# A change to a kernel

A Trainium2 kernel in raw Bass. Each change is traced through the code before it is run; then its result is given, and at the end why.

## The kernel

This version passes the check below. Parts that the changes do not touch are left out, as marked.

~~~python
import concourse.bass as bass
from concourse import mybir
from contextlib import ExitStack, contextmanager
import numpy as np
F32=mybir.dt.float32; F16=mybir.dt.float16; U32=mybir.dt.uint32
ALU=mybir.AluOpType; ACT=mybir.ActivationFunctionType; AX=mybir.AxisListType
NB, NT, KC = 8, 256, 4
DT=0.01; S=1024.0; SW=64.0; US=1.0/(S*SW)
@contextmanager
def cleared(nc, sems):
    yield
    nc.clear_and_free_semaphores(sems)
    nc.all_engine_barrier()
def phase_semaphores(nc, stack):
    own=[]
    stack.enter_context(cleared(nc,own))
    def sem(name):
        own.append(nc.alloc_semaphore(name=name))
        return own[-1]
    return sem
class Chain:
    def __init__(self, eng, sem, base): self.eng, self.sem, self.base, self.n = eng, sem, base, 0
    def did(self, ins):
        self.n += 1; ins.then_inc(self.sem, 1); return self.n
    def after(self, n): self.eng.wait_ge(self.sem, self.base + n)
    def step(self, ins): self.after(self.did(ins))
# ... lines 27 to 29 left out
def consts(nc, K):
    sb=K.sb
    K.ident=sb('ident',[128,128]); K.tri=sb('tri',[128,128]); K.ones=sb('ones',[128,128]); K.iota8=sb('iota8',[128,8])
    s=K.sem('s_consts')
    with nc.Block() as b:
        @b.gpsimd
        def _(e):
            G=nc.gpsimd
            G.memset(K.ident[:],0.0).then_inc(s,1)
            G.memset(K.tri[:],1.0).then_inc(s,1)
            G.memset(K.ones[:],1.0).then_inc(s,1)
            G.iota(K.iota8[:],pattern=[[1,8]],base=0,channel_multiplier=0,allow_small_or_imprecise_dtypes=True).then_inc(s,1)
# ... lines 42 to 48 stand in the diff
        NP=4
        x=side.rearrange('p (i n) -> p i n',n=512); wqk=sb('a_wqk',[128,2,2,64]); wv=sb('a_wv',[128,2,16]); wor=sb('a_wor',[128,16,256]); wos=sb('a_wos',[128,256]); pc=sb('a_pc',[128,4])
        cm=sb('a_cm',[128,4,512]); CB=sb('a_CB',[128,512]); warm=sb('a_warm',[128,8])
        QA=sb('a_QA',[128,2,512]); KA=sb('a_KA',[128,2,512]); QM=sb('a_QM',[128,512]); V4=sb('a_V4',[128,2,4,2,64]); NM=sb('a_NM',[128,4,128])
        PT=sb('a_PT',[128,4,2,512]); CS=sb('a_CS',[128,2,512]); RS=sb('a_RS',[128,2,512]); RV=sb('a_RV',[128,512]); CT=sb('a_CT',[128,2,512])
        ps=[c.enter_context(nc.psum_tensor(f'a_ps{i}',[128,512],F32)) for i in range(8)]
        psE=ps[0:2]; psX=ps[2:4]; psP,psC,psN,psV=ps[4:8]
        s_w=sem('a_w'); s_cm=sem('a_cm'); s_xp=[sem(f'a_x{i}') for i in range(NP)]; s_p=sem('a_p'); s_qk=sem('a_qk'); s_vt=sem('a_vt'); s_v4=sem('a_v4'); s_z=sem('a_z'); s_wos=sem('a_wos'); s_wr=sem('a_wsum'); s_m=sem('a_m')
        s_X=sem('a_X'); s_mx=sem('a_mx'); s_nt=sem('a_nt'); s_qm=sem('a_qm'); s_L=sem('a_L'); s_e=sem('a_e'); s_c=sem('a_c'); s_cs=sem('a_cs'); s_rs=[sem(f'a_rs{i}') for i in range(2)]; s_rc=sem('a_rc'); s_rv=sem('a_rv'); s_ct=sem('a_ct')
        s_o=[sem(f'a_o{i}') for i in range(2)]; s_oc=[sem(f'a_oc{i}') for i in range(2)]
        b_=c.enter_context(nc.Block())
        @b_.sync
        def _(e):
            e.dma_start(x[:,0:4],x_nat[:,0:4]).then_inc(s_xp[0],16)
            for t,d in ((wqk[:],wqk_d),(wv[:],wv_d),(pc[:],pc_d)): e.dma_start(t,d).then_inc(s_w,16)
            for hh in range(2): e.dma_start(cm[hh*64:hh*64+64],cond_row.rearrange('(n h) s -> h n s',h=2)[hh].partition_broadcast(64)).then_inc(s_cm,16)
            for n in range(1,NP): e.dma_start(x[:,4*n:4*n+4],x_nat[:,4*n:4*n+4]).then_inc(s_xp[n],16)
            for o in (0,64): e.dma_start(wor[o:o+16],wo_d).then_inc(s_wos,16)
            e.dma_start(XT[:],xT_d).then_inc(s_res,16)
            for n in range(NP):
                e.wait_ge(s_cs,n+1)
                if n>=2: e.wait_ge(s_rv,n-1)
# ... lines 71 to 76 stand in the diff
        @b_.tensor
        def _(e):
            def proj(n):
# ... lines 80 to 88 left out
            def proj_v(n,kc):
# ... lines 90 to 94 left out
                if kc==3: i.then_inc(s_vt,1)
# ... lines 96 to 121 left out
            def outputs(n):
                e.wait_ge(s_ct,n+1); e.wait_ge(s_e,8*min(n+2,NP)); e.wait_ge(s_mx,8*min(n+3,NP))
                for step in range(4):
# ... lines 125 to 131 stand in the diff
                                j=T.matmul(bank[hh][:,i*256:(i+1)*256],CT[o:o+16,n%2,sc*128:(sc+1)*128],wos[o:o+16,:],start=True,stop=True)
                        else: j=T.matmul(bank[hh][:,:],wos[o:o+16,(step-2)*128:(step-1)*128],CT[o:o+16,n%2,:],start=True,stop=True)
                        j.then_inc(s_o[hh],1)
# ... lines 135 to 137 left out
            for n in range(NP):
                more=n+1<NP
# ... lines 140 to 150 left out
                if more: scan(n+1,2)
                context(n,1)
                scores(n,3)
# ... lines 154 to 161 stand in the diff
            b=2*n+hh; src=((psE,psX)[step%2])[hh]
            if step<2: op(C0T[:,2*step:2*step+2,b*256:(b+1)*256],src[:,:].rearrange('p (h t) -> p h t',h=2)).then_inc(s_oc[hh],1)
            else: op(C0N[:,b*2+step-2,:],src[:,:]).then_inc(s_oc[hh],1)
        @b_.scalar
        def _(e):
            A.activation(warm[:],K.iota8[:],ACT.Exp)
            def evac_v(n):
                e.wait_ge(s_vt,n+1)
                if n>=2: e.wait_ge(s_c,(n-2)*4+4)
                else: e.wait_ge(s_z,3)
                A.activation(V4[:,n%2,:,:,0:16],psV[:,0:128].rearrange('p (k h v) -> p k h v',k=4,h=2),ACT.Copy).then_inc(s_v4,1)
# ... lines 173 to 177 left out
            def evac_c(n):
                e.wait_ge(s_c,n*4+4)
                if n>=2: e.wait_ge(s_ct,n-1); e.wait_ge(s_rs[n%2],n//2*32)
                A.activation(CS[:,n%2,:],psC[:,:],ACT.Copy).then_inc(s_cs,1)
            act=lambda o,i: A.activation(o,i,ACT.Copy)
            evac_v(0)
            for n in range(NP):
                more=n+1<NP
                if n>=1: evac_c(n-1)
# ... lines 187 to 195 stand in the diff
            G.memset(V4[:],1.0).then_inc(s_z,1)
            G.memset(RS[:],1.0).then_inc(s_z,1)
            e.wait_ge(s_wos,32); e.wait_ge(s_z,3)
            for k,j in enumerate((8,4,2,1)):
                for o in (0,64):
                    if k+o>0: e.wait_ge(s_wr,2*k+o//64)
                    dst=wor[o:o+16,0:j,:] if j>1 else wos[o:o+16,:].unsqueeze(1)
                    G.tensor_tensor(dst,wor[o:o+16,0:j,:],wor[o:o+16,j:2*j,:],ALU.add).then_inc(s_wr,1)
            for n in range(NP):
# ... lines 205 to 209 left out
        def _(e):
# ... lines 211 to 230 left out
            def recip(n):
                e.wait_ge(s_rs[n%2],n//2*32+32)
                V.reciprocal(RS[:,n%2,:],RS[:,n%2,:]).then_inc(s_rc,1)
                e.wait_ge(s_rc,n+1)
                if n>=1: e.wait_ge(s_ct,n)
                V.tensor_tensor(RV[:],RS[:,n%2,:],cm[:,n,:],ALU.mult).then_inc(s_rv,1)
            cp=lambda o,i: V.tensor_copy(o,i)
            rows_q(0); rows_k(0)
            for qc in range(4): maximum(0,qc)
            for n in range(NP):
                more=n+1<NP
                if more: rows_q(n+1); rows_k(n+1)
                rows_m(n)
                if more:
                    for qc in range(4):
                        maximum(n+1,qc)
# ... lines 247 to 254 stand in the diff
def route(nc, ch, e, K, L, r, s_d, s_exp):
    V=nc.vector; n=L.shape[1]
    up=lambda a: bc(a[:].unsqueeze(2),[128,n,8])
    io=bc(K.iota8[:].unsqueeze(1),[128,n,8])
    ch.step(V.tensor_reduce(r.mx[:],L,AX.X,ALU.max))
    ch.step(V.tensor_tensor(r.d[:],L,up(r.mx),ALU.subtract))
# ... lines 261 to 263 left out
    ch.step(V.tensor_tensor(r.m[:],r.m[:],io,ALU.add))
    ch.step(V.tensor_reduce(r.idx[:],r.m[:],AX.X,ALU.min))
    ch.step(V.tensor_scalar(r.idx[:],r.idx[:],8.0,None,ALU.add))
    ch.step(V.tensor_tensor(r.oh[:],io,up(r.idx),ALU.is_equal))
    e.wait_ge(s_exp,1)
    ch.step(V.tensor_reduce(r.gate[:],r.ex[:],AX.X,ALU.add))
    ch.step(V.reciprocal(r.gate[:],r.gate[:]))
# ... lines 271 to 282 stand in the diff
        s_w=sem('m_w'); s_wt=[sem(f'm_wt{i}') for i in range(2)]; s_l=sem('m_l'); s_lc=sem('m_lc'); s_lt=sem('m_lt'); s_ch=sem('m_ch'); s_d=sem('m_d'); s_exp=sem('m_exp')
        s_cum=sem('m_cum'); s_idx=sem('m_idx'); s_zero=sem('m_zero'); s_zf=sem('m_zf'); s_sc=sem('m_sc')
        s_up=sem('m_up'); s_silu=sem('m_silu'); s_h=sem('m_h'); s_dn=sem('m_dn'); s_dnc=sem('m_dnc')
        s_xr=sem('m_xr'); s_xt=sem('m_xt'); s_xtc=sem('m_xtc'); s_oe=sem('m_oe'); s_g=[sem(f'm_g{i}') for i in range(16)]; s_gs=sem('m_gs'); s_gt=sem('m_gt'); s_gc=sem('m_gc'); s_ws=[sem(f'm_ws{i}') for i in range(2)]
        V=nc.vector; A=nc.scalar; T=nc.tensor
        NBLK=4
        MS=[128]*5+[64]
        b_=c.enter_context(nc.Block())
# ... lines 291 to 297 stand in the diff
            e.dma_start(xd.rearrange('(r p) n -> p r n',p=128),zero.unsqueeze(1).to_broadcast([128,16,512])).then_inc(s_zf,16)
            def weights(ex,par):
                e.dma_start(w13[par],w13_d[ex]).then_inc(s_ws[par],16)
                e.dma_start(w2[par][:,0:5,:],w2a_d[ex]).then_inc(s_ws[par],16)
                e.dma_start(w2[par][0:64,5,:],w2b_d[ex]).then_inc(s_ws[par],16)
# ... lines 303 to 312 left out
            e.dma_start(wm.rearrange('p (d n) -> p d n',d=4),wih_d).then_inc(s_gw,16)
        @b_.gpsimd
        def _(e):
            e.wait_ge(s_zf,16)
            e.wait_ge(s_idx,2)
            for i in range(16):
                e.indirect_dma_start(xd,IND(sc[:,i:i+1],0),C0N[:,i,:],None,bounds_check=2047,oob_is_err=False).then_inc(s_sc,16)
            e.wait_ge(s_sc,256)
            with looped(e,0,8) as ex:
                e.wait_ge(s_xt, ex)
                e.dma_start(xr[:],xd.rearrange('(r s p) n -> r p s n',p=128,s=2)[ex]).then_inc(s_xr,16)
            e.wait_ge(s_oe,256)
            for i in range(16):
                e.indirect_dma_start(C0N[:,i,:],None,oe,IND(ga[:,i:i+1],0),bounds_check=2047,oob_is_err=False).then_inc(s_g[i],16)
# ... lines 327 to 340 stand in the diff
                    st=m%2; a,bb=ps[st*2],ps[st*2+1]
                    if m<5 and not (isinstance(u0,int) and u0+m<2): e.wait_ge(s_h, u0+m-1)
                    for half,dst in ((0,a),(1,bb)):
                        if m==4 and half==1: e.wait_ge(s_h, u0+4)
# ... lines 345 to 351 stand in the diff
                for dc in range(4):
                    dst=ps[4+dc%2]
                    if dc==0: e.wait_ge(s_dnc, k*4)
                    if dc>=2: e.wait_ge(s_dnc, k*4+dc-1)
                    for m,M in enumerate(MS):
                        i=T.matmul(dst[:,:],w2[1][0:M,m,dc*128:(dc+1)*128],hT[0:M,m,:],start=m==0,stop=m==5)
# ... lines 358 to 361 left out
            T.matmul(ps[6][:,0:128],K.tri[:],oh,start=True,stop=False,skip_group_check=True)
# ... lines 363 to 391 left out
            for g in range(16):
                e.wait_ge(s_gs,g+1)
                if g>=4: e.wait_ge(s_gc,g-3)
                for d in range(4):
                    i=T.transpose(ps[g%4][:,d*128:(d+1)*128],C0N[:,g,d*128:(d+1)*128],K.ident[:])
# ... lines 397 to 405 stand in the diff
                for m,M in enumerate(MS):
                    st=m%2
                    e.wait_ge(s_up,u0+m+1)
                    if not (isinstance(u0,int) and u0+m<2): e.wait_ge(s_h,u0+m-1)
                    A.activation(sA[0:M,st,0:n],ps[st*2][0:M,0:n],ACT.Silu).then_inc(s_silu,1)
# ... lines 411 to 413 left out
            def evac_x():
                A.activation(XdT[:,0:2,:].rearrange('p d n -> p (d n)'),ps[6][:,:],ACT.Copy)
                A.activation(XdT[:,2:4,:].rearrange('p d n -> p (d n)'),ps[7][:,:],ACT.Copy).then_inc(s_xtc,1)
            evac_x()
            def expert(ex,last):
# ... lines 419 to 422 left out
                for s in range(2):
                    e.wait_ge(s_dn,ex*2+16+s+1)
                    e.wait_ge(s_oe,ex*32)
                    A.activation(ob[s],ps[4+s][:,:],ACT.Copy).then_inc(s_dnc,1)
                    e.wait_ge(s_dnc,ex*2+16+s+1)
                    e.dma_start(oe.rearrange('(r s p) n -> r s p n',p=128,s=2)[ex,s],ob[s]).then_inc(s_oe,16)
            with looped(e,0,7) as ex: expert(ex,False)
            expert(7,True)
            for g in range(16):
                e.wait_ge(s_g[g],16)
                A.activation(C0N[:,g,:],C0N[:,g,:],ACT.Copy,scale=gk[:,g:g+1]).then_inc(s_gs,1)
# ... lines 434 to 439 stand in the diff
            route(nc,ch,e,K,ps[7][:,0:128].rearrange('p (i x) -> p i x',x=8),r,s_d,s_exp)
            V.tensor_copy(r.mx[:],r.idx[:]).then_inc(s_idx,1)
            def hs(u0,n):
                for m,M in enumerate(MS):
                    st=m%2
                    e.wait_ge(s_silu,u0+m+1)
                    V.tensor_tensor(hT[0:M,m,0:n],sA[0:M,st,0:n],ps[st*2+1][0:M,0:n],ALU.mult).then_inc(s_h,1)
            def shared(k):
                hs(k*6,512)
                for dc in range(4):
                    e.wait_ge(s_dn,k*4+dc+1)
                    V.tensor_tensor(XT[:,dc,bass.ds(k*512,512)],XT[:,dc,bass.ds(k*512,512)],ps[4+dc%2][:,:],ALU.add).then_inc(s_dnc,1)
# ... lines 452 to 467 left out
            for g in range(16):
                e.wait_ge(s_gt,g+1)
                dst=XT[:,:,g*128:(g+1)*128]
                V.tensor_tensor(dst,dst,ps[g%4][:,:].rearrange('p (d n) -> p d n',d=4),ALU.add).then_inc(s_gc,1)
def gates(nc, K, XT, GRZ, HQ, wih, s_gw, whi, wlo, chi, clo, bhn, whh_d, bih_d, bhh_d, wT_d):
    with ExitStack() as c:
        sb=lambda n,s,d=F32: c.enter_context(nc.sbuf_tensor(n,s,d)); sem=phase_semaphores(nc,c)
        V=nc.vector; A=nc.scalar; T=nc.tensor
        wc=sb('g_wc',[128,4,512]); bgi=sb('g_bgi',[128,12]); bhh=sb('g_bhh',[128,12])
        ps=[c.enter_context(nc.psum_tensor(f'w_ps{i}',[128,512],F32)) for i in range(8)]
        s_w=sem('w_in'); s_wc=sem('w_chunk'); s_gi=sem('w_gi'); s_gc=sem('w_gc'); s_sp=sem('w_split'); s_b=sem('w_bias')
# ... lines 479 to 488 left out
        def _(e):
            e.wait_ge(s_gw,16)
# ... lines 491 to 499 left out
        def _(e):
            e.wait_ge(s_b,2)
            with looped(e,0,4) as k:
                for m in range(12):
                    dst=GRZ[:,m,bass.ds(k*2,2),:] if m<8 else HQ[:,m-8,bass.ds(k*2,2),:]
                    e.wait_ge(s_gi, k*12+m+1)
                    A.activation(dst.rearrange('p b t -> p (b t)'),ps[m%4][:,:],ACT.Identity,bias=bgi[:,m:m+1]).then_inc(s_gc,1)
        @b_.vector
        def _(e):
            e.wait_ge(s_w,32)
            V.tensor_tensor(bgi[:,0:8],bgi[:,0:8],bhh[:,0:8],ALU.add).then_inc(s_b,1)
            V.tensor_copy(m4(bhn[:]),bc(bhh[:,8:12].unsqueeze(2),[128,4,8])).then_inc(s_b,1)
            for i in range(4):
# ... lines 513 to 516 left out
                e.wait_ge(s_sp,i*3+1)
                V.scalar_tensor_tensor(wc[:],wc[:],SW,hi,ALU.mult,ALU.subtract).then_inc(s_sp,1)
                e.wait_ge(s_sp,i*3+2)
# ... lines 520 to 526 stand in the diff
        V=nc.vector; G=nc.gpsimd; A=nc.scalar; T=nc.tensor
        c0=sb('s_c0',[128,32]); warm=sb('s_warm',[128,32])
        hl=sb('g_hl',[128,KC,2,NB],F16); HS=sb('g_HS',[128,2,KC,TL,NB])
        b1=sb('g_b1',[128,32]); hn=sb('g_hn',[128,32]); a1=sb('g_a1',[128,2,32]); ar_=sb('g_ar',[128,32]); az=sb('g_az',[128,32])
        rg=sb('g_r',[128,32]); zg=sb('g_z',[128,32]); tq=sb('g_t',[128,32]); w=sb('g_w',[128,32]); n=sb('g_n',[128,32]); dd=sb('g_d',[128,32]); mm_=sb('g_m',[128,32]); hS=sb('g_hS',[128,32])
        wb=wm[:,0:2048].rearrange('p (d n) -> p d n',d=4); bb=sb('l_bb',[128,4]); ar=wm[:,2048:2592].rearrange('p (d n) -> p d n',d=4); bw=wm[:,2592:3104]
# ... lines 533 to 536 left out
        bi=sb('k_bias',[128,32]); D=sb('k_D',[128,32]); E0=sb('k_E0',[128,32]); G0=sb('k_G0',[128,32]); AQ=sb('k_AQ',[128,2,32]); AP=sb('k_AP',[128,32]); B0=sb('k_B',[128,2,32])
# ... lines 538 to 540 left out
        s_c=sem('in_cond'); s_lw=sem('in_lora'); s_i=sem('init')
        g_hi=sem('g_hi'); g_lo=sem('g_lo'); g_mm=[sem(f'g_mm_{x}') for x in 'rzn']; g_ar=sem('g_ar'); g_az=sem('g_az'); g_sr=sem('g_sr'); g_sz=sem('g_sz'); g_w=sem('g_w'); g_th=sem('g_tanh'); g_hS=sem('g_hS'); g_h=sem('g_h')
        l_h=sem('l_h'); l_ht=sem('l_ht'); l_tr=sem('l_tr'); l_hm=sem('l_hm'); l_o=sem('l_o'); l_x=sem('l_x')
        k_q=sem('k_q'); k_q0=sem('k_q0'); k_hi=sem('k_hi'); k_t=sem('k_tanh'); k_sq=sem('k_sq'); k_lo=sem('k_lo'); k_mm=sem('k_mm'); k_p=sem('k_p'); k_u=sem('k_u'); k_out=sem('k_out'); k_D=sem('k_D'); k_aq=sem('k_aq'); k_ap=sem('k_ap'); s_d=sem('dve')
# ... lines 545 to 551 left out
        hh=h*EPS/6
# ... lines 553 to 564 left out
        def _(e):
# ... lines 566 to 582 left out
            def experts(s):
# ... lines 584 to 586 left out
                if i<2:
                    if i==0:
                        e.wait_ge(g_h,TL*(j+1))
# ... lines 590 to 594 left out
                if 2<=i<10:
                    for u in (2*(i-2),2*(i-2)+1):
                        dc,d=u//4,u%4
                        T.matmul(pso[:,dc*128:(dc+1)*128],wb[:,d,dc*128:(dc+1)*128],hs[:,d,:],start=u==0,stop=False,skip_group_check=True)
                if i==4:
                    e.wait_ge(l_ht,j+1)
                    T.transpose(pst[:,0:128],ht[:],K.ident[:]).then_inc(l_tr,1)
                if i in (10,11):
# ... lines 603 to 605 left out
                    if i==11: x.then_inc(l_o,1)
# ... lines 607 to 616 left out
        def _(e):
# ... lines 618 to 639 left out
            for t in range(NT):
                s=t+LEAD
                for k in range(4):
# ... lines 643 to 648 left out
                    if k==0:
                        A.activation(AQ[:,0,:],q[:,0,:],ACT.Copy,scale=h*a*EPS-1).then_inc(k_aq,1)
                        A.activation(AQ[:,1,:],q[:,0,:],ACT.Copy,scale=cC).then_inc(k_aq,1)
                        e.wait_ge(k_p,t+1)
                        A.activation(AP[:],p[:],ACT.Copy,scale=1-BETA*hh*cG).then_inc(k_ap,1)
# ... lines 654 to 658 left out
        def _(e):
            def drive(t):
                if t%TL==0: e.wait_ge(l_x,4*(t//TL+1))
                if t>0: e.wait_ge(k_u,t)
                G.tensor_tensor(m4(D[:]),XT[:,:,:,t],m4(bi[:]),ALU.add).then_inc(k_D,1)
# ... lines 664 to 675 left out
        def _(e):
# ... lines 677 to 725 left out
            def experts(s,part):
                j,i=s//TL-1,s%TL
                if j<0 or j>=NT//TL: return
                if i==2 and part==0:
                    e.wait_ge(l_h,j+1)
                    at['mx']=ch.did(V.tensor_reduce(mx[:],psh[:,128:136],AX.X,ALU.max))
                elif i==2:
                    ch.after(at['mx'])
                    at['mk']=ch.did(V.scalar_tensor_tensor(mk[:],psh[:,128:136],mx[:,0:1],io[:],ALU.is_ge,ALU.mult))
                elif i==3 and part==0:
                    ch.after(at['mk'])
                    at['ix']=ch.did(V.tensor_reduce(ix[:],mk[:],AX.X,ALU.min))
# ... lines 738 to 746 stand in the diff
            V.tensor_copy(hl[:,:,0,:],m4(c0[:])).then_inc(g_hi,1)
            V.tensor_scalar(bi[:],bi[:],-SHIFT,None,ALU.add).then_inc(s_i,1)
            V.tensor_scalar(io[:],K.iota8[:],-8.0,None,ALU.add).then_inc(s_i,1)
            low(0)
            e.wait_ge(s_i,2)
            V.tensor_copy(io16[:].rearrange('p (x r) -> p x r',r=16),bc(io[:].unsqueeze(2),[128,8,16])).then_inc(s_i,1)
# ... lines 753 to 848 left out
def retrieve_experts(nc, K, XT, HQ, wm, mem, s_pw, rows_d, bup_d, bdn_d, wqr_d, keys_d, de_d, ue_d):
    with ExitStack() as c:
        sb=lambda n,s,d=F32: c.enter_context(nc.sbuf_tensor(n,s,d)); sem=phase_semaphores(nc,c)
        V=nc.vector; A=nc.scalar; T=nc.tensor; G=nc.gpsimd
        NS, NTL = 8, 16
# ... lines 854 to 856 left out
        R=sb('r_mem',[128,4096]); HF=HQ.rearrange('p d n -> p (d n)')
        hT=R[:,0:4096].rearrange('p (k n) -> p k n',k=2); U=wm[:,0:4096].rearrange('p (m n) -> p m n',m=16)
        kbd=R[:,0:1024].rearrange('p (m a n) -> p m a n',a=2,n=64); keys=R[:,1024:1536].rearrange('p (m n) -> p m n',n=64)
        Zs=[x.rearrange('p (t c) -> p t c',c=32) for x in (wm[:,0:4096],mem[:,8192:12288])]
        Ws=[x.rearrange('p (c t) -> p c t',t=128) for x in (wm[:,0:4096],R[:,0:4096])]
        A1=mem[:,12288:14336].rearrange('p (j c) -> p j c',c=32); rB=mem[:,14336:16384].bitcast(F16)
# ... lines 863 to 868 stand in the diff
        CR=sb('p_cr',[128,2,3,64]); r16=sb('p_r16',[128,2,64],F16); PM=sb('p_pm',[128,16,3,64]); z=sb('e_z',[128,64]); zw=sb('e_zw',[128,2,64])
        bank=lambda n: c.enter_context(nc.psum_tensor(n,[128,512],F32))
        psu=[bank('p_up0'),bank('p_up1')]; psd=bank('p_dn'); pss=[[bank(f'p_sim{i}{j}') for j in range(2)] for i in range(2)]; psq=bank('p_pq')
        psz=[psu[0],psu[1],psd]; pst=pss[0]; psw=[psu,pss[1]]; pso=[psd,psq]
        s_w=sem('p_w'); s_kw=sem('p_keys'); s_kb=sem('p_kbd'); s_io=sem('p_iota'); s_m=sem('p_mm'); s_mc=sem('p_mc')
        s_u=sem('p_up'); s_uc=sem('p_uc'); s_h=sem('p_h'); s_hc=sem('p_hc'); s_sim=sem('p_sim'); s_simr=sem('p_simr'); s_d=sem('p_d'); s_ex=sem('p_ex'); s_cr=sem('p_cr'); s_r=sem('p_r'); s_rd=[sem(f'p_rd{i}') for i in range(2)]; s_pq=sem('p_pq'); s_pm=sem('p_pm'); s_ch=sem('p_dve')
        s_de=[sem(f'p_de{i}') for i in range(4)]; s_rb=[sem(f'e_rb{i}') for i in range(2)]; s_bt=sem('e_bt'); s_z=sem('e_dense'); s_zc=sem('e_dense_out'); s_t=sem('e_picked'); s_pr=sem('e_prod'); s_red=sem('e_red'); s_zw=sem('e_zw'); s_wt=sem('e_weight')
        s_ue=[sem(f'e_ue{i}') for i in range(8)]; s_bp=sem('e_bp'); s_aw=sem('e_aw'); s_W=sem('e_spread'); s_wc=sem('e_spread_out'); s_o=sem('e_out'); s_x=sem('e_x')
        b_=c.enter_context(nc.Block())
        @b_.sync
        def _(e):
# ... lines 880 to 886 left out
            def spread(n):
                i,q=n//4,n%4
                if n>=NTL*4: return
                if n>=2: e.wait_ge(s_bt,n-1)
                else: e.wait_ge(s_m,1)
                e.wait_ge(s_rd[i%2],(i//2+1)*16)
                e.dma_start(rB[:,(n%2)*2048:(n%2+1)*2048].rearrange('p (b x) -> p b x',b=2),rows_d[i].rearrange('(b q x) -> q b x',b=2,q=4)[q].partition_broadcast(128)).then_inc(s_rb[n%2],16)
# ... lines 894 to 903 left out
            for x in range(8):
                if x==0: e.wait_ge(s_z,8*NTL)
                if x==4: e.wait_ge(s_t,4*NTL)
                if x==6: e.wait_ge(s_red,NTL)
                e.dma_start(ue[:,x*4:x*4+4,:],ue_d[:,x*4:x*4+4,:]).then_inc(s_ue[x],16)
        @b_.gpsimd
        def _(e):
            G.iota(ior[:],pattern=[[1,128]],base=0,channel_multiplier=0,allow_small_or_imprecise_dtypes=True).then_inc(s_io,1)
            G.iota(iop[:],pattern=[[1,1]],base=0,channel_multiplier=1,allow_small_or_imprecise_dtypes=True).then_inc(s_io,1)
        @b_.tensor
        def _(e):
# ... lines 915 to 958 left out
            def pick(i,q):
# ... lines 960 to 967 left out
                x.then_inc(s_t,1)
            def scatter(i,q):
                if i>=NTL: return
                n=i*4+q
                e.wait_ge(s_aw,i+1); e.wait_ge(s_bp,n+1)
                if n>=2: e.wait_ge(s_wc,2*(n-1))
                else: e.wait_ge(s_simr,NTL)
# ... lines 975 to 981 stand in the diff
                    e.wait_ge(s_wc,8*i+8)
                    if i>=2: e.wait_ge(s_x,i-1)
                    elif i==1: e.wait_ge(s_pm,NTL)
# ... lines 985 to 996 left out
            similar(NTL-2); similar(NTL-1)
            for c4 in range(8): dense(0,c4)
            pairs(NTL-4); pairs(NTL-3)
            for i in range(NTL):
                for q in range(4):
# ... lines 1002 to 1014 stand in the diff
                n=s*8+m//2
                if m%2==0: e.wait_ge(s_u,n+1)
# ... lines 1017 to 1025 left out
            def paired(i):
                e.wait_ge(s_pq,i+1)
                A.activation(PM[:,i].rearrange('p y j -> p (y j)'),psq[:,0:192],ACT.Copy).then_inc(s_pm,1)
            def store(i,c4):
# ... lines 1030 to 1032 left out
                if c4==0 and i>=2: e.wait_ge(s_t,4*i-4)
                A.activation(Zs[i%2][:,:,c4*4:c4*4+4].rearrange('p t c -> p c t'),psz[n%3][:,:].rearrange('p (c t) -> p c t',c=4),ACT.Copy).then_inc(s_zc,1)
            def weight(i):
                e.wait_ge(s_zw,i+1)
                A.activation(PM[:,i,2,:],zw[:,i%2,:],ACT.Silu).then_inc(s_wt,1)
            def spread(i,q):
                n=i*4+q
                e.wait_ge(s_W,n+1)
                if q==0 and i>=2: e.wait_ge(s_o,i-1)
                for b in range(2):
                    A.activation(Ws[i%2][:,:,b*64+q*16:b*64+q*16+16].rearrange('p c j -> p j c'),psw[b][n%2][:,:].rearrange('p (j c) -> p j c',c=32),ACT.Copy).then_inc(s_wc,1)
            e.wait_ge(s_w,32)
            for s in range(NS):
# ... lines 1046 to 1048 left out
                if s==0:
                    e.wait_ge(s_m,1)
                    for n in range(4): A.activation(M[:,n//2,(n%2)*512:(n%2+1)*512],pss[n//2][n%2][:,:],ACT.Copy).then_inc(s_mc,1)
# ... lines 1052 to 1054 left out
            weigh(NTL-3)
            for c4 in range(8): store(0,c4)
            paired(NTL-4); paired(NTL-3)
            for i in range(NTL):
# ... lines 1059 to 1069 stand in the diff
            ch=Chain(e,s_ch,0); at={}
            io=bc(K.iota8[:].unsqueeze(1),[128,64,8])
            pkf=pk[:].rearrange('p h k -> p (h k)')
# ... lines 1073 to 1077 left out
            def top_places(i):
                ch.after(at['s8'])
                at['al']=ch.did(V.tensor_tensor(al.rearrange('p h (a b) -> p h a b',a=8),bc(s8[:,0:8,:].unsqueeze(3),[128,8,8,8]),bc(s8[:,8:16,:].unsqueeze(2),[128,8,8,8]),ALU.add))
# ... lines 1081 to 1083 left out
            def best_pairs(i):
# ... lines 1085 to 1088 left out
                V.tensor_tensor(d[:],sc[:],bc(sc[:,:,0:1],[128,8,8]),ALU.subtract).then_inc(s_d,1)
# ... lines 1090 to 1117 left out
            def shares(i):
# ... lines 1119 to 1121 left out
                V.tensor_tensor(CR[:,i%2,2,:].rearrange('p (h k) -> p h k',h=8),ex[:],bc(sm[:].unsqueeze(2),[128,8,8]),ALU.mult).then_inc(s_cr,1)
            def best(i): best_pairs(i); indices(i); shares(i)
            def rows_hot(n):
# ... lines 1125 to 1127 left out
                if i>=1: e.wait_ge(s_t,n-3)
                else: e.wait_ge(s_u,8*NS)
                V.tensor_scalar(HF[:,q*2048:(q+1)*2048],rB[:,(n%2)*2048:(n%2+1)*2048],iop[:,0:1],None,ALU.is_equal).then_inc(s_bt,1)
            def chunks_hot(i):
                if i>=NTL: return
                e.wait_ge(s_pm,i+1)
                if i==0: e.wait_ge(s_sim,NTL)
                at['A1']=ch.did(V.tensor_tensor(A1,bc(ior[:,0:32].unsqueeze(1),[128,64,32]),bc(PM[:,i,0,:].unsqueeze(2),[128,64,32]),ALU.is_equal))
            def product(n):
                i,q=n//4,n%4
                e.wait_ge(s_t,n+1)
                if q==0: ch.after(at['A1'])
                V.tensor_tensor(A1[:,q*16:(q+1)*16,:],pst[n%2][:,:].rearrange('p (j c) -> p j c',c=32),A1[:,q*16:(q+1)*16,:],ALU.mult).then_inc(s_pr,1)
            def picked(i):
                e.wait_ge(s_pr,4*i+4)
                V.tensor_reduce(z[:],A1,AX.X,ALU.add).then_inc(s_red,1)
                e.wait_ge(s_red,i+1)
                if i>=2: e.wait_ge(s_wt,i-1)
                V.tensor_tensor(zw[:,i%2,:],z[:],PM[:,i,2,:],ALU.mult).then_inc(s_zw,1)
# ... lines 1147 to 1155 stand in the diff
                e.wait_ge(s_wt,i+1)
                ch.step(V.tensor_tensor(AW,bc(ior[:,0:32].unsqueeze(1),[128,64,32]),bc(PM[:,i,0,:].unsqueeze(2),[128,64,32]),ALU.is_equal))
                V.tensor_tensor(AW,AW,bc(PM[:,i,2,:].unsqueeze(2),[128,64,32]),ALU.mult).then_inc(s_aw,1)
            def result(i):
                e.wait_ge(s_o,i+1)
                x=XT[:,:,i*128:(i+1)*128]
                V.tensor_tensor(x,x,pso[i%2][:,:].rearrange('p (d n) -> p d n',d=4),ALU.add).then_inc(s_x,1)
# ... lines 1163 to 1167 left out
            for i in range(NTL-2): top_scores(i); top_places(i); best(i)
            for q in range(4): rows_hot(q)
            top_scores(NTL-2); top_places(NTL-2)
            chunks_hot(0)
            for i in range(NTL):
# ... lines 1173 to 1187 stand in the diff
                pairs_hot(4*i+11)
                result(i)
def attn3(nc, K, XT, CT3, wq_d, wo_d, cond_row, pc_d, rd, ar, br, bw, ar_d, br_d, bw_d, s_fw):
    with ExitStack() as c:
        sb=lambda n,s,d=F32: c.enter_context(nc.sbuf_tensor(n,s,d)); sem=K.sem
        V=nc.vector; A=nc.scalar; T=nc.tensor; G=nc.gpsimd
        NP=32
# ... lines 1195 to 1199 left out
        ps=[c.enter_context(nc.psum_tensor(f't_ps{i}',[128,512],F32)) for i in range(8)]
        psE=ps[0:2]; psX=ps[2:4]; psP,psC,psN,psV=ps[4:8]
        s_w=sem('t_w'); s_c0=sem('t_cm0'); s_cw=sem('t_cm_wo'); s_xt=sem('t_xt'); s_xn=sem('t_xn'); s_m=sem('t_m'); s_p=sem('t_p'); s_qk=sem('t_qk'); s_qs=sem('t_qs'); s_vt=sem('t_vt'); s_v4=sem('t_v4'); s_z=sem('t_z')
        s_X=sem('t_X'); s_mx=sem('t_mx'); s_nt=sem('t_nt'); s_qm=sem('t_qm'); s_L=sem('t_L'); s_e=sem('t_e'); s_c=sem('t_c'); s_cs=sem('t_cs'); s_rs=[sem(f't_rs{i}') for i in range(2)]; s_rc=sem('t_rc'); s_rd=[sem(f't_rd{i}') for i in range(2)]; s_rb=[sem(f't_rb{i}') for i in range(2)]; s_ct=sem('t_ct'); s_o=sem('t_o'); s_oc=sem('t_oc')
        b_=c.enter_context(nc.Block())
        @b_.sync
        def _(e):
            for t,dd in ((wq[:],wq_d),(pc[:],pc_d)): e.dma_start(t,dd).then_inc(s_w,16)
            e.dma_start(cm[:,0:1],cond_row[0:1].partition_broadcast(128)).then_inc(s_c0,16)
            e.dma_start(cm[:,1:8],cond_row[1:8].partition_broadcast(128)).then_inc(s_cw,16)
            e.dma_start(wo[:],wo_d).then_inc(s_cw,16)
# ... lines 1211 to 1223 left out
        def _(e):
# ... lines 1225 to 1243 left out
            def turn_max(n):
                e.wait_ge(s_mx,n*8+8)
                if n>=1: e.wait_ge(s_qm,n)
                e.wait_ge(s_xn,(n+1)//4+1 if n<NP-1 else 8)
                if n>=5: e.wait_ge(s_oc,2*((n-1)//4))
# ... lines 1249 to 1251 left out
            def turn_v(n):
# ... lines 1253 to 1255 left out
                if n>=6: e.wait_ge(s_oc,2*((n-2)//4))
                for kc in range(4):
                    i=T.transpose(psV[:,kc*128:(kc+1)*128],qs[:,kc*128:(kc+1)*128],K.ident[:])
                i.then_inc(s_vt,1)
# ... lines 1260 to 1307 left out
        def _(e):
# ... lines 1309 to 1328 left out
            def evac_c(n):
                e.wait_ge(s_c,n*4+4)
                if n>=2: e.wait_ge(s_ct,n-1)
                if n>=2: e.wait_ge(s_rs[n%2],n//2*32)
                A.activation(CS[:,n%2,:],psC[:,:],ACT.Copy).then_inc(s_cs,1)
# ... lines 1334 to 1359 left out
        def _(e):
# ... lines 1361 to 1381 left out
            def recip(n):
                e.wait_ge(s_rs[n%2],n//2*32+32)
                V.reciprocal(RC[:,n%2,:],RC[:,n%2,:]).then_inc(s_rc,1)
# ... lines 1385 to 1399 left out
def lora3(nc, K, XT, HT, ar, br, bw, s_w, out, s_x):
    with ExitStack() as c:
        sb=lambda n,s,d=F32: c.enter_context(nc.sbuf_tensor(n,s,d)); sem=K.sem
        V=nc.vector; A=nc.scalar; T=nc.tensor
        lg=sb('f_lg',[128,2,512]); r=route_bufs(sb,'f',16); og=sb('f_og',[128,16,8]); ohT=sb('f_ohT',[8,2048]); ex8=sb('f_ex8',[8,512]); mk=sb('f_mk',[128,4,512]); hm=sb('f_hm',[128,2,4,512])
        ps=[c.enter_context(nc.psum_tensor(f'f_ps{i}',[128,512],F32)) for i in range(8)]
        psH=ps[0:4]; psT=ps[4]; psM=ps[4:6]; psL=ps[6:8]; psO=ps[6:8]
        s_l=sem('f_l'); s_lc=sem('f_lc'); s_lt=sem('f_lt'); s_ch=sem('f_ch'); s_d=sem('f_d'); s_exp=sem('f_exp'); s_oh=sem('f_oh'); s_ot=sem('f_ot'); s_otc=sem('f_otc'); s_e8=sem('f_e8')
# ... lines 1408 to 1420 left out
        def _(e):
            def logits(g):
# ... lines 1423 to 1425 left out
                i.then_inc(s_l,1)
# ... lines 1427 to 1434 left out
            def outputs(k,dc):
                if dc==0: e.wait_ge(s_hm,4*k+4)
                if 4*k+dc>=2: e.wait_ge(s_oc,4*k+dc-1)
                for m in range(4):
                    i=T.matmul(psO[dc%2][:,:],bw[:,m,dc*128:(dc+1)*128],hm[:,k%2,m,:],start=m==0,stop=m==3)
                i.then_inc(s_o,1)
# ... lines 1441 to 1443 left out
            e.wait_ge(s_lc,4)
# ... lines 1445 to 1463 left out
        def _(e):
            e.wait_ge(s_w,64); e.wait_ge(s_e8,2)
            for g in range(2):
                e.wait_ge(s_l,g+1)
                for o in (0,64): A.activation(lg[o:o+8,g,:],psL[g][o:o+8,:],ACT.Identity,bias=br[o:o+8,0:1]).then_inc(s_lc,1)
            e.wait_ge(s_ch,2)
            A.activation(r.ex[:],r.d[:],ACT.Exp).then_inc(s_exp,1)
            for k in range(4):
                e.wait_ge(s_ot,k+1)
                A.activation(ohT[:,cols(k)],ps[4+k][0:8,:],ACT.Copy,scale=1.0/64).then_inc(s_otc,1)
            for k in range(4):
                for m in range(4):
                    e.wait_ge(s_m,k*4+m+1)
                    if k>=1: e.wait_ge(s_hm,4*k-4+m+1)
                    A.activation(mk[:,m,:],psM[m%2][:,:],ACT.Copy).then_inc(s_mk,1)
        @b_.vector
        def _(e):
            V.memset(lg[0:72],0.0).then_inc(s_e8,1)
            V.tensor_copy(ex8[:].rearrange('p (x r) -> p x r',r=64),bc(K.ident[0:8,0:8].unsqueeze(2),[8,8,64])).then_inc(s_e8,1)
# ... lines 1483 to 1485 left out
            V.tensor_tensor(og[:],r.oh[:],bc(r.gate[:].unsqueeze(2),[128,16,8]),ALU.mult).then_inc(s_oh,1)
# ... lines 1487 to 1492 left out
            def result(k):
                for dc in range(4):
                    e.wait_ge(s_o,k*4+dc+1)
                    V.tensor_tensor(XT[:,dc,cols(k)],psO[dc%2][:,:],XT[:,dc,cols(k)],ALU.add).then_inc(s_oc,1)
# ... lines 1497 to 1500 left out
def decoder_layers(nc, x_nat, xT, cond, cond32, wqk0, wv0, pc0, wo0, wg, w13, w2a, w2b, sw13, sw2a, sw2b,
                   wih, whh, bih, bhh, wb, bb, ar1, bw1, couplingT, bias32, wup, bup, wdn, bdn, wq, keys, deT, ue,
                   wq3, wo3, pc, ar3, br3, bw3, out):
    with ExitStack() as c:
        K=NS()
        K.sb=lambda n,s,d=F32: c.enter_context(nc.sbuf_tensor(n,s,d))
        K.sem=lambda n: c.enter_context(nc.semaphore(n))
        consts(nc,K)
        XT=K.sb('XT',[128,4,2048]); s_x=K.sem('s_x')
        xd=nc.dram_tensor('expert_rows',[2048,512],F32,kind='Internal').ap()
        rows=nc.dram_tensor('expert_places',[16,8192],F16,kind='Internal').ap()
        rd=nc.dram_tensor('sum_rows',[2,64,16],F32,kind='Internal').ap()
        oe=nc.dram_tensor('expert_out',[2048,512],F32,kind='Internal').ap()
        with ExitStack() as c1:
            HQ=c1.enter_context(nc.sbuf_tensor('HQ',[128,4,8,256],F32))
            v4=lambda a: a[:].rearrange('p d (b t) -> p d b t',b=NB)
            with ExitStack() as c2:
# ... lines 1518 to 1526 stand in the diff
                    sb=lambda n,s,d=F32: c3.enter_context(nc.sbuf_tensor(n,s,d))
                    whi=sb('g_whi',[128,4,1536],F16); wlo=sb('g_wlo',[128,4,1536],F16); chi=sb('k_whi',[128,4,512],F16); clo=sb('k_wlo',[128,4,512],F16); bhn=sb('g_bhn',[128,32])
                    gates(nc,K,XT,GRZ,HQ,wm[:].rearrange('p (d n) -> p d n',d=4),s_gw,whi,wlo,chi,clo,bhn,whh,bih,bhh,couplingT)
                    scan(nc,K,v4(XT),GRZ,HQ,wm[:],whi,wlo,chi,clo,bhn,cond32,bias32,wb,bb,ar1,bw1,wup_s,wdn_s,wup,wdn,s_pw)
                QT=HQ[:].rearrange('p d b t -> p d (b t)')
                retrieve_experts(nc,K,XT,QT,wm[:],flat,s_pw,rows,bup,bdn,wq,keys,deT,ue)
            ar=c1.enter_context(nc.sbuf_tensor('f_ar',[128,4,520],F32)); br=c1.enter_context(nc.sbuf_tensor('f_br',[128,1],F32)); bw=c1.enter_context(nc.sbuf_tensor('f_bw',[128,4,512],F32)); s_fw=K.sem('f_w')
            attn3(nc,K,XT,QT,wq3,wo3,cond,pc,rd,ar[:],br[:],bw[:],ar3,br3,bw3,s_fw)
            lora3(nc,K,XT,QT,ar,br,bw,s_fw,out,s_x)
def kernel(x, cond_2048, **w):
# ... lines 1537 to 1542 left out
    wqk0=np.zeros((256,2,64),np.float32); pc0=np.zeros((128,4),np.float32)
# ... lines 1544 to 1555 left out
    ins=dict(
        x_nat=x.reshape(8,2,128,512).transpose(2,0,1,3).reshape(128,16,512),
        xT=x.transpose(2,0,1).reshape(4,128,2048).transpose(1,0,2),
        cond=cond, cond32=cond.T.reshape(4,128,8).transpose(1,0,2).reshape(128,32),
        wqk0=rows(wqk0.reshape(256,128)).reshape(128,2,2,64), wv0=rows(w['L0_cond_Wv'][1]), pc0=pc0, wo0=w['L0_cond_Wo'].reshape(16,16,256).transpose(1,0,2),
        wg=rows(w['L0_ffn_Wg']),
        w13=np.concatenate([w['L0_ffn_W1'],w['L0_ffn_W3']],2).reshape(8,4,128,1408).transpose(0,2,1,3),
        w2a=w2[:,:640].reshape(8,5,128,512).transpose(0,2,1,3), w2b=w2[:,640:],
        sw13=rows(np.concatenate([w['L0_ffn_sw1'],w['L0_ffn_sw3']],1)), sw2a=rows(sw2[:640]), sw2b=sw2[640:],
        wih=rows(w['L1_cond_W_ih']), whh=rows(w['L1_cond_W_hh']), bih=vec(w['L1_cond_b_ih']), bhh=vec(w['L1_cond_b_hh']),
# ... lines 1566 to 1587 left out
~~~

## The check

Each version is built for the chip and then run in the instruction-level simulator with its race detector on. The run must end, and the outputs must be finite and agree with the reference within bounds. A version can fail by a data race, a semaphore race, a deadlock, NaN or inf, wrong values, a read of memory that it has not written, or a refusal by the build. The simulator fills memory that was never written with NaN and refuses most reads of bytes that still belong to an earlier tile.

## Change 1, to the kernel above

~~~diff
--- before.py
+++ after.py
@@ -42,7 +42,7 @@
             e.wait_ge(s,4)
             G.affine_select(out=K.ident[:],in_=K.ident[:],compare_op=ALU.not_equal,fill=1.0,base=0,pattern=[[-1,128]],channel_multiplier=1)
             G.affine_select(out=K.tri[:],in_=K.tri[:],compare_op=ALU.is_ge,fill=0.0,base=0,pattern=[[1,128]],channel_multiplier=-1)
-def attn0(nc, K, XT, s_res, C0T, C0N, side, xT_d, x_nat, wqk_d, wv_d, wo_d, cond_row, pc_d):
+def attn0(nc, K, XT, s_res, C0T, C0N, side, xT_d, x_nat, wqk_d, wv_d, wo_d, cond_row, pc_d, sw13_d, s_sw):
     with ExitStack() as c:
         sb=lambda n,s,d=F32: c.enter_context(nc.sbuf_tensor(n,s,d)); sem=phase_semaphores(nc,c)
         V=nc.vector; A=nc.scalar; T=nc.tensor; G=nc.gpsimd
@@ -71,6 +71,9 @@
                 else: e.wait_ge(s_z,3)
                 e.dma_start(RS[0:32,n%2],CS[32:64,n%2]).then_inc(s_rs[n%2],16)
                 e.dma_start(RS[64:96,n%2],CS[96:128,n%2]).then_inc(s_rs[n%2],16)
+                if n==2:
+                    e.wait_ge(s_vt,NP)
+                    e.dma_start(side[:,0:8*H].rearrange('p (d n) -> p d n',d=4),sw13_d).then_inc(s_sw,16)
         def evicted(e,n):
             if n>0:
                 for hh in range(2): e.wait_ge(s_oc[hh],n)
@@ -125,7 +128,7 @@
                     bank=(psE,psX)[step%2]
                     for hh in range(2):
                         o=hh*64
-                        if step>=2: e.wait_ge(s_oc[hh],4*n+step-1)
+                        if step>=2 or n==NP-1: e.wait_ge(s_oc[hh],4*n+step-1)
                         if step<2:
                             for i in range(2):
                                 sc=step*2+i
@@ -154,8 +157,9 @@
                 if more: scan(n+1,3)
                 context(n,2)
                 if n==0: e.wait_ge(s_wr,8)
-                if n>=1: outputs(n-1)
+                if 1<=n<NP-1: outputs(n-1)
             context(NP-1,3)
+            outputs(NP-2)
             outputs(NP-1)
         def copy_out(e,op,n,hh,step):
             e.wait_ge(s_o[hh],4*n+step+1)
@@ -187,9 +191,9 @@
                 exps(n,0)
                 if more: evac_v(n+1)
                 for kc in range(1,4): exps(n,kc)
+                if n==NP-1: evac_c(n)
                 if n>=1:
                     for step in range(4): copy_out(e,act,n-1,0,step)
-            evac_c(NP-1)
             for step in range(4): copy_out(e,act,NP-1,0,step)
         @b_.gpsimd
         def _(e):
@@ -247,8 +251,9 @@
                         if qc==1 and n>=1: recip(n-1)
                 elif n>=1: recip(n-1)
                 if n>=1:
-                    for step in range(4): copy_out(e,cp,n-1,1,step)
-            recip(NP-1)
+                    for step in range(4):
+                        copy_out(e,cp,n-1,1,step)
+                        if n==NP-1 and step==1: recip(n)
             for step in range(4): copy_out(e,cp,NP-1,1,step)
 H=704
 def bc(ap,shape): return ap.to_broadcast(shape)
@@ -271,12 +276,12 @@
 def route_bufs(sb,t,n):
     r=NS(); r.mx=sb(t+'_mx',[128,n]); r.d=sb(t+'_d',[128,n,8]); r.m=sb(t+'_m',[128,n,8]); r.idx=sb(t+'_idx',[128,n]); r.oh=sb(t+'_oh',[128,n,8]); r.ex=sb(t+'_ex',[128,n,8]); r.gate=sb(t+'_gate',[128,n])
     return r
-def moe0(nc, K, XT, s_res, C0T, C0N, side, wm, s_gw, wih_d, wg_d, w13_d, w2a_d, w2b_d, sw13_d, sw2a_d, sw2b_d, xd, oe):
+def moe0(nc, K, XT, s_res, C0T, C0N, side, wm, s_gw, wih_d, wg_d, w13_d, w2a_d, w2b_d, s_sw, sw2a_d, sw2b_d, xd, oe):
     CAP=256
     with ExitStack() as c:
         sb=lambda n,s,d=F32: c.enter_context(nc.sbuf_tensor(n,s,d)); sem=K.sem
         wg=sb('m_wg',[128,4,8]); w13=[wm[:,0:8*H].rearrange('p (d n) -> p d n',d=4),side[:,0:8*H].rearrange('p (d n) -> p d n',d=4)]; w2=[sb(f'm_w2{i}',[128,6,512]) for i in range(2)]
-        lg=sb('m_lg',[8,2048]); r=route_bufs(sb,'m',16)
+        lg=sb('m_lg',[128,2,512]); r=route_bufs(sb,'m',16)
         pos=sb('m_pos',[128,16,8]); ps1=sb('m_place',[128,16]); keep=sb('m_keep',[128,16]); gk=sb('m_gk',[128,16]); fl=sb('m_fl',[128,16]); sc=sb('m_sc',[128,16],U32); ga=sb('m_ga',[128,16],U32)
         zero=wm[:,8*H:8*H+512]; xr=sb('m_xr',[128,2,512]); XdT=side[:,5632:6656].rearrange('p (d n) -> p d n',d=4); sA=side[:,6656:7680].rearrange('p (s n) -> p s n',s=2); hT=sb('m_hT',[128,6,512]); ob=[side[:,7680:8192],sb('m_ob1',[128,512])[:]]
         ps=[c.enter_context(nc.psum_tensor(f'm_ps{i}',[128,512],F32)) for i in range(8)]
@@ -291,7 +296,6 @@
         @b_.sync
         def _(e):
             e.dma_start(wg[:],wg_d).then_inc(s_w,16)
-            e.dma_start(w13[1],sw13_d).then_inc(s_wt[1],16)
             e.dma_start(w2[1][:,0:5,:],sw2a_d).then_inc(s_wt[1],16)
             e.dma_start(w2[1][0:64,5,:],sw2b_d).then_inc(s_wt[1],16)
             e.wait_ge(s_zero,1)
@@ -327,14 +331,15 @@
         @b_.tensor
         def _(e):
             e.wait_ge(s_w,16)
-            for k in range(4):
-                if k>=1: e.wait_ge(s_lc,k)
+            for g in range(2):
                 for d in range(4):
-                    i=T.matmul(ps[6][0:8,:],wg[:,d,:],C0T[:,d,k*512:(k+1)*512],start=d==0,stop=d==3)
+                    for x in range(2):
+                        i=T.matmul(ps[6-2*g][x*64:x*64+8,:],wg[:,d,:],C0T[:,d,(2*g+x)*512:(2*g+x+1)*512],start=d==0,stop=d==3)
                 i.then_inc(s_l,1)
             e.wait_ge(s_lc,4)
-            for i in range(16):
-                j=T.matmul(ps[7][:,i*8:i*8+8],lg[:,i*128:(i+1)*128],K.ident[0:8,0:8],start=True,stop=True)
+            for g in range(2):
+                for i in range(4):
+                    j=T.matmul(ps[7][:,0:128].rearrange('p (k i x) -> p k i x',k=4,i=4)[:,2*g:2*g+2,i,:],lg[0:72,g,i*128:(i+1)*128],K.ident[0:72,:].rearrange('p (x c) -> p x c',x=2)[:,:,0:8],start=True,stop=True)
             j.then_inc(s_lt,1)
             def up(x,par,u0,n):
                 for m,M in enumerate(MS):
@@ -345,7 +350,7 @@
                         for d in range(4):
                             i=T.matmul(dst[0:M,0:n],w13[par][:,d,half*H+m*128:half*H+m*128+M],x(d),start=d==0,stop=d==3)
                     i.then_inc(s_up,1)
-            e.wait_ge(s_wt[1],48)
+            e.wait_ge(s_sw,16); e.wait_ge(s_wt[1],32)
             def shared(k):
                 up(lambda d:C0T[:,d,bass.ds(k*512,512)],1,k*6,512)
                 e.wait_ge(s_h, k*6+6)
@@ -397,9 +402,10 @@
                 i.then_inc(s_gt,1)
         @b_.scalar
         def _(e):
-            for k in range(4):
-                e.wait_ge(s_l,k+1)
-                A.activation(lg[:,k*512:(k+1)*512],ps[6][0:8,:],ACT.Copy).then_inc(s_lc,1)
+            e.wait_ge(s_zero,2)
+            for g in range(2):
+                e.wait_ge(s_l,g+1)
+                for o in (0,64): A.activation(lg[o:o+8,g,:],ps[6-2*g][o:o+8,:],ACT.Copy).then_inc(s_lc,1)
             e.wait_ge(s_ch,2)
             A.activation(r.ex[:],r.d[:],ACT.Exp).then_inc(s_exp,1)
             def silu(u0,n):
@@ -434,6 +440,7 @@
         @b_.vector
         def _(e):
             V.memset(zero,0.0).then_inc(s_zero,1)
+            V.memset(lg[0:72],0.0).then_inc(s_zero,1)
             ch=Chain(e,s_ch,0)
             e.wait_ge(s_res,16)
             e.wait_ge(s_lt,1)
@@ -520,7 +527,7 @@
                 V.tensor_scalar(lo,wc[:],S,None,ALU.mult).then_inc(s_sp,1)
 EPS, ALPHA, BETA = 0.08, 0.7, 0.8
 SHIFT=ALPHA/BETA
-LEAD, TL = 32, 16
+LEAD, TL = 29, 16
 def scan(nc, K, XT, GRZ, HQ, wm, whi, wlo, chi, clo, bhn, cond_d, bias_d, wb_d, bb_d, ar_d, bw_d, wup, wdn, wup_d, wdn_d, s_pw):
     with ExitStack() as c:
         sb=lambda n,s,d=F32: c.enter_context(nc.sbuf_tensor(n,s,d)); sem=phase_semaphores(nc,c)
@@ -738,9 +745,9 @@
                 elif i==3:
                     ch.after(at['ix'])
                     V.scalar_tensor_tensor(ht[:],io16[:],ix[:,0:1],psh[:,0:128],ALU.is_equal,ALU.mult).then_inc(l_ht,1)
-                elif i in (12,13):
-                    dc=2*(i-12)+part
-                    e.wait_ge(l_o,j+1)
+                elif i==12:
+                  e.wait_ge(l_o,j+1)
+                  for dc in (2*part,2*part+1):
                     x=XT[:,dc,:,j*TL:(j+1)*TL].rearrange('p b t -> p t b')
                     V.scalar_tensor_tensor(x,pso[:,dc*128:(dc+1)*128].rearrange('p (t b) -> p t b',b=NB),bb[:,dc:dc+1],x,ALU.add,ALU.add).then_inc(l_x,1)
             e.wait_ge(s_c,32)
@@ -863,6 +870,7 @@
         BT=HF.rearrange('p (q b j s) -> p q b j s',q=4,b=2,j=16); Bp=HF.rearrange('p (q j r) -> p q j r',q=4,j=16)
         sel=sb('p_sel',[128,2048]); al=sel[:,0:512].rearrange('p (h x) -> p h x',h=8); eq=sel[:,512:1536].rearrange('p (s n i) -> p s n i',s=2,i=8)
         AW=sel[:].rearrange('p (j c) -> p j c',c=32)
+        B0=[x.rearrange('p (j r) -> p j r',r=128) for x in (wm[:,4096:6144],R[:,0:2048],R[:,2048:4096],HF[:,0:2048])]
         bup=sb('p_bup',[128,16]); bdn=sb('p_bdn',[128,2]); ior=sb('p_ior',[128,128]); iop=sb('p_iop',[128,1])
         s8=sb('p_s8',[128,16,8]); i8=sb('p_i8',[128,16,8],U32); i8f=sb('p_i8f',[128,16,8]); sc=sb('p_sc',[128,8,8]); pk=sb('p_pk',[128,8,8],U32); ab=sb('p_ab',[128,2,64],U32); abf=sb('p_abf',[128,2,64])
         xy=sb('p_xy',[128,2,64]); ix=sb('p_ix',[128,64]); ixs=sb('p_ixs',[128,64],U32); cru=sb('p_cru',[128,2,64],U32); d=sb('p_d',[128,8,8]); ex=sb('p_ex',[128,8,8]); sm=sb('p_sm',[128,8])
@@ -975,7 +983,8 @@
                 for j in range(16):
                     for b in range(2):
                         for h in range(2):
-                            x=T.matmul(psw[b][n%2][h*64:(h+1)*64,j*32:(j+1)*32],Bp[b*64:(b+1)*64,q,j,h*64:(h+1)*64],AW[b*64:(b+1)*64,q*16+j,:],start=True,stop=True)
+                            hot=B0[q] if i==0 else Bp[:,q]
+                            x=T.matmul(psw[b][n%2][h*64:(h+1)*64,j*32:(j+1)*32],hot[b*64:(b+1)*64,j,h*64:(h+1)*64],AW[b*64:(b+1)*64,q*16+j,:],start=True,stop=True)
                 x.then_inc(s_W,1)
             def combine(i,q):
                 if q==0:
@@ -1002,13 +1011,15 @@
                     dense(i+1,2*q)
                     pick(i,q)
                     dense(i+1,2*q+1)
+                    if i==NTL-1: scatter(0,q)
                 if i==1: pairs(NTL-2)
                 if i==3: pairs(NTL-1)
-            for q in range(4): scatter(0,q)
             for i in range(NTL):
                 for q in range(4):
-                    scatter(i+1,q)
+                    if i>=1: scatter(i+1,q)
+                    elif q==3: scatter(1,2); scatter(1,3)
                     combine(i,q)
+                    if i==0 and q<2: scatter(1,q)
         @b_.scalar
         def _(e):
             def hidden(s,m):
@@ -1059,11 +1070,12 @@
                 for q in range(4):
                     store(i+1,2*q); store(i+1,2*q+1)
                     if q==1 and i>=1: weight(i-1)
+                    if i==NTL-1: spread(0,q)
                 if i==0: weigh(NTL-2)
                 if i==1: paired(NTL-2); weigh(NTL-1)
                 if i==3: paired(NTL-1)
             weight(NTL-1)
-            for i in range(NTL):
+            for i in range(1,NTL):
                 for q in range(4): spread(i,q)
         @b_.vector
         def _(e):
@@ -1147,9 +1159,11 @@
             def pairs_hot(n):
                 if n>=4*NTL: return
                 i,q=n//4,n%4
-                if i>=1: e.wait_ge(s_W,n-3)
-                else: e.wait_ge(s_t,4*NTL-3+q)
-                V.tensor_tensor(Bp[:,q],bc(ior[:].unsqueeze(1),[128,16,128]),bc(PM[:,i,1,q*16:(q+1)*16].unsqueeze(2),[128,16,128]),ALU.is_equal).then_inc(s_bp,1)
+                if i==0 and q>=1: e.wait_ge(s_t,4*NTL-3)
+                if i==1: e.wait_ge(s_t,4*NTL)
+                if i==1 and q==0: e.wait_ge(s_W,4)
+                if i>=2: e.wait_ge(s_W,n-3)
+                V.tensor_tensor(B0[q] if i==0 else Bp[:,q],bc(ior[:].unsqueeze(1),[128,16,128]),bc(PM[:,i,1,q*16:(q+1)*16].unsqueeze(2),[128,16,128]),ALU.is_equal).then_inc(s_bp,1)
             def weights_hot(i):
                 if i>=NTL: return
                 if i>=1: e.wait_ge(s_W,4*i)
@@ -1173,15 +1187,16 @@
                 for q in range(4):
                     product(4*i+q)
                     rows_hot(4*i+4+q)
+                    if i==NTL-1 and q<3: pairs_hot(q+1)
                 if i==0: best(NTL-2)
                 picked(i)
                 chunks_hot(i+1)
                 if i==1: top_scores(NTL-1); top_places(NTL-1); best(NTL-1)
-            for q in range(4): pairs_hot(q)
-            weights_hot(0)
-            for q in range(3): pairs_hot(4+q)
+                if i==NTL-4: weights_hot(0)
+                if i==NTL-3: pairs_hot(0)
+            for q in range(1,4): pairs_hot(4+q)
+            pairs_hot(4)
             weights_hot(1)
-            pairs_hot(7)
             for i in range(NTL):
                 for q in range(3): pairs_hot(4*i+8+q)
                 weights_hot(i+2)
@@ -1518,9 +1533,10 @@
                 GRZ=c2.enter_context(nc.sbuf_tensor('GRZ',[128,8,8,256],F32))
                 flat=GRZ[:].rearrange('p m b t -> p (m b t)')
                 C0T=HQ[:].rearrange('p d b t -> p d (b t)'); C0N=flat[:,0:8192].rearrange('p (i n) -> p i n',n=512); side=flat[:,8192:16384]
-                attn0(nc,K,XT,s_x,C0T,C0N,side,xT,x_nat,wqk0,wv0,wo0,cond,pc0)
+                s_sw=K.sem('m_sw13')
+                attn0(nc,K,XT,s_x,C0T,C0N,side,xT,x_nat,wqk0,wv0,wo0,cond,pc0,sw13,s_sw)
                 wm=c2.enter_context(nc.sbuf_tensor('wm',[128,6144],F32)); s_gw=K.sem('s_gw')
-                moe0(nc,K,XT,s_x,C0T,C0N,side,wm[:],s_gw,wih,wg,w13,w2a,w2b,sw13,sw2a,sw2b,xd,oe)
+                moe0(nc,K,XT,s_x,C0T,C0N,side,wm[:],s_gw,wih,wg,w13,w2a,w2b,s_sw,sw2a,sw2b,xd,oe)
                 wup_s=flat[:,0:8192].rearrange('p (d n) -> p d n',d=4); wdn_s=flat[:,8192:12288].rearrange('p (c n) -> p c n',c=16)
                 s_pw=c2.enter_context(nc.semaphore('p_weights'))
                 with ExitStack() as c3:
~~~

### Trace

1. Hunks in order.
- attn0 gains `sw13_d, s_sw`.
- Sync sends sw13 into `side[:,0:8*H]` at n==2.
- `outputs` waits on `s_oc` at steps 0 and 1 for n==3.
- outputs(2) moves behind context(3,3).
- Scalar `evac_c(3)` and vector `recip(3)` move forward.
- moe0: `lg` becomes [128,2,512]; logits go to ps[6] and ps[4] at partitions 0 and 64; the turning matmuls, the waits and a memset (`s_zero`) change.
- scan: LEAD goes from 32 to 29; the expert result falls wholly at i==12.
- retrieve: `B0` in wm, R and HF; scatter(0,·), spread(0,·), pairs_hot(0..3) and weights_hot(0) run earlier; tail orders change.
- The caller makes `s_sw` and passes the arguments.

2. sw13 DMA. `side` is x in attn0. 8*704=5632 columns are x rows 0..10, so pieces 0..2 of `x[:,4*n:4*n+4]`. Is x still read? `e.wait_ge(s_vt,NP)` needs proj_v(3) complete, and TensorE matmuls complete in program order. Piece 3 (rows 12..15) is not overwritten. Can the wait stall sync? `evac_v(n+1)` at scalar n=2 already needs `s_vt`>=4, and sync gets there after `s_cs`>=3, which is evac_c(2) at scalar n=3. The wait is already met. `s_sw` is a K.sem, so the attn0 clearing does not touch it. The DMA may outlive attn0; moe0 puts XdT, sA and ob[0] at 5632 and above, and tensor waits `s_sw,16`. `s_wt[1]` falls from 48 to 32 for two remaining DMAs. Closed.

3. attn0 tail. outputs(3) step 0 writes psE, last filled by outputs(2) step 2, the 11th copy; the wait is 4*3+0-1=11. Step 1 writes psX, the 12th copy; the wait is 12. Both match, and they are needed because `s_ct`>=4 no longer implies copy_out(2). outputs(2) waits s_e>=32 and s_mx>=32.

Is there a cycle? Scalar evac_c(3) needs s_c>=16 from context(3,3), which tensor issues before outputs(2). Vector: recip(2), two copies, then recip(3), which needs `s_rs[1]`>=64 (from s_cs 4) and s_ct>=3 (from recip(2)). Tensor outputs(2) step 2 needs s_oc>=9 and step 3 needs 10; both vector copies stand before recip(3), and scalar copies follow evac_c(3). CS[1] is guarded by s_ct>=2 and s_rs[1]>=32. No cycle.

4. moe0 logits. For g=0: ps[6] partitions 0..7 and 64..71; for g=1: ps[4]. Two accumulation groups are interleaved in one bank. Does the second `start` clear the first's bits? The Trainium skill (PSUM) states that the zero region is the bank times the 32-partition quadrants written; partitions 0 and 64 are different quadrants, and M=8 rounds to one quadrant each. It also allows different column tiles into one bank at once. Closed.

5. Turning matmuls. `lg[0:72,g,...]` contracts 72 rows, of which 8..63 get no logits. Would they be NaN times zero? `V.memset(lg[0:72],0.0)` fills them, and scalar waits `s_zero,2` before overwriting 0..7 and 64..71; tensor waits `s_lc,4`, two increments per g. Rhs columns are ident 0..7 and 64..71, shape [72,2,8]; the output is [128,2,8] at k=2g+x, column (4k+i)*8, equal to the old i*8 for token tile 4k+i. For g=1,i=3,x=1: column 120, tile 15. Right. Sync's `s_zero,1` still meets the first memset, since VectorE is strict FIFO. ps[4] is reused by shared only after s_lc>=4. lg shrinks from 8192 to 4096 bytes a partition.

6. scan. Block j is finished at s=16(j+1)+12=16j+28; step t=16j now runs at s=16j+29. Does `drive(16j)` wait on something later than itself? It needs `l_x`>=4(j+1): two parts of two increments, both at s=16j+28, one step earlier. For j=0 that is s=28, the last trip of a 29-step lead. `l_o` comes from tensor i==11, s=16j+27, before vector's i==12. The last block j=15 finishes at s=268, below 256+29=285. `drive(t)` also waits `k_u,t`, so D is rewritten only after step t-1 used it. Where vector calls each part inside a step, and the GPSIMD step order, are left out; slack is one step. Nothing printed closes a cycle.

7. B0 places. B0[0]=wm[4096:6144], outside Zs[0], Ws[0] and U (0:4096). Other users, if any, stand in lines left out. pairs_hot(0) at i=13 has no wait of its own, but chunks_hot(0) had vector wait s_pm>=1 and s_sim>=16, so the sim phase and everything tensor issued before it is complete. B0[1] and B0[2] are R, formerly hT, kbd and keys; pairs_hot(1) and pairs_hot(2) wait s_t>=4*16-3=61, which is pick(15,0), issued on tensor behind dense(15,7), the last dense call to read hT. B0[3]=HF[0:2048] is BT's q=0 part, read last by pick(15,0); pairs_hot(3) waits s_t>=4*16-3=61, which is that pick. Later overwriters: spread(1,0) writes Ws[1]=R after s_W>=5, behind scatter(0,3) on tensor; pairs_hot(4) writes HF[0:2048] after s_W>=4. Closed.

8. Early scatter and spread. scatter(0,0) writes psu[0], once a dense bank. pick(15,0) must have all of Zs[1], so the stores from psu are past; its wait line is left out, but it precedes scatter(0,0) in the queue. pss[1] is guarded by s_simr>=16; pick uses pss[0], another bank. spread(0,0) writes Ws[0]=Zs[0], read last by pick(14,3); its s_W>=1 comes after that on tensor. weights_hot(0) at i=12 overwrites sel, whose al/eq use ended with best(15) at i=1, and waits s_wt>=1.

Trips at i=15: pick 61, scatter(0,0) with s_bp 1; product(60), pairs_hot(1); pick 62, scatter(0,1) with s_bp 2; scatter(0,2) needs s_wc 2 (spread(0,0)) and s_bp 3, from after product(61); scatter(0,3) needs s_wc 4 and s_bp 4, from after product(62)=pick(15,2). Scalar's weight(14), between spreads, needs s_zw 15 from vector i=14. picked(15) needs s_wt 14, weight(13), at scalar i=14. No cycle.

9. Counter order. Vector now issues pairs 5,6,7 and then 4, so `s_bp`>=5 is met by pair 5. Could scatter(1,0) read Bp[:,0] before pairs_hot(4) writes it? scatter also waits `s_aw,i+1`=2, from weights_hot(1), issued behind pairs_hot(4) on strict-FIFO VectorE. When s_aw is 2, s_bp is 8. The order holds through s_aw. Pairs 5..7 overwrite HF parts 1..3 after s_t>=64, when all picks are done.

10. Tail on tensor: combine(0,0), scatter(1,0), combine(0,1), scatter(1,1), combine(0,2), scatter(1,2), scatter(1,3), combine(0,3). s_wc needs are 6, 8, 10, 12; spread(1,0) and (1,1) need s_W 5 and 6, already issued. Vector pairs 8..10 need s_W 5..7 and weights_hot(2) needs 8, all before combine(0,3), so result(0)'s s_o is reachable. combine(0,0) needs s_wc 8, the four early spreads. ue sits behind s_z, s_t and s_red, all reached. scatter(2,0): s_bp 9, s_aw 3, s_wc 14, all reachable.

11. Weighing. No printed line yields a fault. The riskiest access is scatter(1,0) reading Bp[:,0] under the reordered s_bp count; `e.wait_ge(s_aw,i+1)` closes it. The one-step slack of LEAD=29 against unseen lines is the remaining doubt, as a possible deadlock. The forecast is a pass.

Verdict before the run: it passes the check (chance of passing: 84 in 100).

### Result

The version passed the check. It also gave the right result on a Trainium2 chip.

## Why change 1 passed

A near version failed with a data race:

~~~text
PsumBankConflict: PSUM bank conflict (core 0): PE WRITE(a_ps0) and the earlier Activation READ(a_ps0) both use PSUM bank 0, partitions 0-31, and nothing orders them: the earlier instruction is Activation instruction #52 and engine PE is only synchronized with Activation instructions through #51.
Prior Instruction I-649 : ACT Activation wait:S[a_o0]>=11 out=[dt.float32@GRZ_set+4096:[[16384, 128], [1, 512]]] in=[dt.float32@a_ps0_set:[[512, 128], [1, 512]], 0, 1, 0] func=ActivationFunctionType.Copy  update:S[a_oc0]++1
[cut]
~~~

From that version to this one:

~~~diff
--- before.py
+++ after.py
@@ -129,5 +129,5 @@
                     for hh in range(2):
                         o=hh*64
-                        if step>=2: e.wait_ge(s_oc[hh],4*n+step-1)
+                        if step>=2 or n==NP-1: e.wait_ge(s_oc[hh],4*n+step-1)
                         if step<2:
                             for i in range(2):
~~~

The easiest place to break is the first write of outputs(3) into psE. The change puts `outputs(NP-2)` directly before `outputs(NP-1)`, and moves `evac_c(n)` and `recip(n)` ahead of copies of block 2. Earlier, scalar ran `evac_c(NP-1)` and vector ran `recip(NP-1)` after all those copies, so the printed `e.wait_ge(s_ct,n+1)` with value 4 covered them on both engines. Now it does not.

The line that keeps order is `if step>=2 or n==NP-1: e.wait_ge(s_oc[hh],4*n+step-1)`. For n=3 it waits for 11 at step 0 (psE) and 12 at step 1 (psX), exactly the block-2 copies of steps 2 and 3.

The near version lacked only `or n==NP-1`. Its message names a scalar read of a_ps0 with `wait:S[a_o0]>=11`, which is copy_out(2, step 2), hh=0. TensorE was synchronized through #51, fitting the wait for 10 at outputs(2) step 3; the read was #52. The unnumbered PE write is likely outputs(3) step 0. The deciding rule is in the message and the PSUM page: two engines on one bank and quadrant must be ordered.

The trace in hindsight. The forecast was right. Step 3 decided it: it paired waits 11 and 12 with the 11th and 12th copies and said they are needed because `s_ct`>=4 no longer implies copy_out(2). The near run confirms that for psE. Step 11 ranked scatter(1,0) as riskiest instead; its closing line, `e.wait_ge(s_aw,i+1)`, does hold. Step 2 on other reads of x, step 6 on the calls inside a scan step, step 7 on other users of the B0 places and step 8 on pick's wait rested partly on left-out lines. The simulator pass settles the LEAD=29 deadlock doubt and shows no reported conflict in those places; the separate chip run gave the right result.

To carry over. When a tail is reordered so that a block's copies no longer precede the event that its successor waits on, recount the copy-out semaphore for each reused PSUM bank and check that the successor's first write waits for the last reader.
